# Feed-forward middle sweeps: ordering of the vector engine's product and maximum over the shared output buffer, and the `maxed` semaphore's counts

A Trainium2 kernel in raw Bass, reviewed for correctness before it was run.

## The reference

~~~python
import numpy as np
import jax
import jax.numpy as jnp
def _softmax(x, axis=-1):
    return jax.nn.softmax(x, axis=axis)
def _gelu(x):
    return jax.nn.gelu(x, approximate=True)
def _silu(x):
    return jax.nn.silu(x)
def _sigmoid(x):
    return jax.nn.sigmoid(x)
def _layernorm(x, axis=-1, eps=1e-05):
    m = jnp.mean(x, axis=axis, keepdims=True)
    v = jnp.var(x, axis=axis, keepdims=True)
    return (x - m) / jnp.sqrt(v + eps)
def _scatter_add(tgt, idx, src, axis=0):
    return tgt.at[idx].add(src)
def _segment_sum(src, seg, n):
    return jax.ops.segment_sum(src, seg, n)
kernel_name = 'mk_decoder_postln_d1_seqx_r4_6a3bc6'
def setup_inputs(seed: int=0):
    np.random.seed(seed)
    _w = jnp.asarray
    def _rec_inputs():
        import jax
        import jax.numpy as jnp
        _rk = jax.random.key(seed)
        x = -0.0002928 + 1 * jax.random.normal(jax.random.fold_in(_rk, 1), (64, 128, 256), jnp.float32)
        _lenS = 128 - jax.random.randint(jax.random.fold_in(_rk, 7), (64,), 0, max(1, 128 // 4) + 1, jnp.int32)
        _lenS2 = 128 - jax.random.randint(jax.random.fold_in(_rk, 8), (64,), 0, max(1, 128 // 4) + 1, jnp.int32)
        _ctx_1024P = jax.random.normal(jax.random.fold_in(_rk, 11), (64, 16, 256), jnp.float32)
        _ctx_1024c = jax.random.dirichlet(jax.random.fold_in(_rk, 511), 0.3 * jnp.ones((16,), jnp.float32), (64, 128))
        _ctx_1024t = jnp.einsum('bsk,bkd->bsd', _ctx_1024c, _ctx_1024P)
        _ctx_1024t = _ctx_1024t * jax.lax.rsqrt(jnp.mean(jnp.square(_ctx_1024t)) + 1e-12) * 0.953939
        ctx_1024 = -1.39393e-06 + 0.999914 * (_ctx_1024t + 0.3 * jax.random.normal(jax.random.fold_in(_rk, 611), (64, 128, 256), jnp.float32))
        return (x, ctx_1024)
    x, ctx_1024 = _rec_inputs()
    def _L0_attn_setup():
        import jax, jax.numpy as jnp
        import numpy as np
        B, S, D, H = (4, 512, 256, 16)
        HD = D // H
        LB = 0.0
        EPS = 1e-05
        key = jax.random.key(seed)
        ks = jax.random.split(key, 8)
        s = 1.0 / np.sqrt(D)
        W = lambda k: jax.random.normal(k, (D, D), jnp.float32) * s
        return {'x': jax.random.normal(ks[0], (B, S, D), jnp.float32), 'Wq': W(ks[1]), 'Wk': W(ks[2]), 'Wv': W(ks[3]), 'Wf': W(ks[4]), 'bf': jnp.zeros((D,), jnp.float32), 'Wg': W(ks[5]), 'Wout': W(ks[6]), 'gamma': jnp.ones((D,), jnp.float32), 'beta': jnp.zeros((D,), jnp.float32)}
    _L0_attn_all = _L0_attn_setup()
    _L0_attn_in = {k: v for k, v in _L0_attn_all.items() if k in ('Wq', 'Wk', 'Wv', 'Wf', 'bf', 'Wg', 'Wout', 'gamma', 'beta')}
    del _L0_attn_all
    def _L0_xattn_setup():
        import jax, jax.numpy as jnp
        import numpy as np
        import math
        EMBED_DIM = 256
        NUM_HEADS = 16
        HEAD_DIM = EMBED_DIM // NUM_HEADS
        SCALE = math.sqrt(HEAD_DIM)
        key = jax.random.key(seed)
        ks = jax.random.split(key, 12)
        B, S, D = (2, 512, EMBED_DIM)
        s = 1.0 / math.sqrt(D)
        return {'query': jax.random.normal(ks[0], (B, S, D), jnp.float32), 'key': jax.random.normal(ks[1], (B, S, D), jnp.float32), 'value': jax.random.normal(ks[2], (B, S, D), jnp.float32), 'Wq': jax.random.normal(ks[3], (D, D), jnp.float32) * s, 'bq': jax.random.normal(ks[4], (D,), jnp.float32) * 0.01, 'Wk': jax.random.normal(ks[5], (D, D), jnp.float32) * s, 'bk': jax.random.normal(ks[6], (D,), jnp.float32) * 0.01, 'Wv': jax.random.normal(ks[7], (D, D), jnp.float32) * s, 'bv': jax.random.normal(ks[8], (D,), jnp.float32) * 0.01, 'Wo': jax.random.normal(ks[9], (D, D), jnp.float32) * s, 'bo': jax.random.normal(ks[10], (D,), jnp.float32) * 0.01}
    _L0_xattn_all = _L0_xattn_setup()
    _L0_xattn_in = {k: v for k, v in _L0_xattn_all.items() if k in ('Wq', 'bq', 'Wk', 'bk', 'Wv', 'bv', 'Wo', 'bo')}
    del _L0_xattn_all
    def _L0_ffn_setup():
        import jax, jax.numpy as jnp
        import numpy as np
        BLOCK = 32
        W_BITS = 4
        ACT_BITS = 16
        def act_qdq(x):
            qmax = 2.0 ** (ACT_BITS - 1) - 1.0
            scale = jnp.maximum(jnp.max(jnp.abs(x)) / qmax, 1e-12)
            return jnp.clip(jnp.round(x / scale), -qmax - 1.0, qmax) * scale
        def fixed_qdq_u16(x):
            scale = 1.0 / 65536.0
            return jnp.clip(jnp.round(x / scale), 0.0, 65535.0) * scale
        def lpbq_dequant(w):
            O, I = w.shape
            qmax = 2.0 ** (W_BITS - 1) - 1.0
            wb = w.reshape(O, I // BLOCK, BLOCK)
            s = jnp.maximum(jnp.max(jnp.abs(wb), axis=-1, keepdims=True) / qmax, 1e-12)
            wq = jnp.clip(jnp.round(wb / s), -qmax - 1.0, qmax) * s
            return wq.reshape(O, I)
        key = jax.random.key(seed)
        k1, k2, k3, k4 = jax.random.split(key, 4)
        B, S, H, I = (2, 1024, 256, 768)
        x = jax.random.normal(k1, (B, S, H), jnp.float32)
        w_gate = jax.random.normal(k2, (I, H), jnp.float32) * 0.02
        w_up = jax.random.normal(k3, (I, H), jnp.float32) * 0.02
        w_down = jax.random.normal(k4, (H, I), jnp.float32) * 0.02
        return {'x': x, 'w_gate': w_gate, 'w_up': w_up, 'w_down': w_down}
    _L0_ffn_all = _L0_ffn_setup()
    _L0_ffn_in = {k: v for k, v in _L0_ffn_all.items() if k in ('w_gate', 'w_up', 'w_down')}
    del _L0_ffn_all
    return {'x': x, 'ctx_1024': ctx_1024, 'L0_attn_Wq': _L0_attn_in['Wq'], 'L0_attn_Wk': _L0_attn_in['Wk'], 'L0_attn_Wv': _L0_attn_in['Wv'], 'L0_attn_Wf': _L0_attn_in['Wf'], 'L0_attn_bf': _L0_attn_in['bf'], 'L0_attn_Wg': _L0_attn_in['Wg'], 'L0_attn_Wout': _L0_attn_in['Wout'], 'L0_attn_gamma': _L0_attn_in['gamma'], 'L0_attn_beta': _L0_attn_in['beta'], 'L0_xattn_Wq': _L0_xattn_in['Wq'], 'L0_xattn_bq': _L0_xattn_in['bq'], 'L0_xattn_Wk': _L0_xattn_in['Wk'], 'L0_xattn_bk': _L0_xattn_in['bk'], 'L0_xattn_Wv': _L0_xattn_in['Wv'], 'L0_xattn_bv': _L0_xattn_in['bv'], 'L0_xattn_Wo': _L0_xattn_in['Wo'], 'L0_xattn_bo': _L0_xattn_in['bo'], 'L0_ffn_w_gate': _L0_ffn_in['w_gate'], 'L0_ffn_w_up': _L0_ffn_in['w_up'], 'L0_ffn_w_down': _L0_ffn_in['w_down']}
def reference(x, ctx_1024, L0_attn_Wq, L0_attn_Wk, L0_attn_Wv, L0_attn_Wf, L0_attn_bf, L0_attn_Wg, L0_attn_Wout, L0_attn_gamma, L0_attn_beta, L0_xattn_Wq, L0_xattn_bq, L0_xattn_Wk, L0_xattn_bk, L0_xattn_Wv, L0_xattn_bv, L0_xattn_Wo, L0_xattn_bo, L0_ffn_w_gate, L0_ffn_w_up, L0_ffn_w_down):
    import jax
    import jax.numpy as jnp
    def _L0_attn_ref(x, Wq, Wk, Wv, Wf, bf, Wg, Wout, gamma, beta):
        import jax, jax.numpy as jnp
        import numpy as np
        B, S, D, H = (4, 512, 256, 16)
        HD = D // H
        LB = 0.0
        EPS = 1e-05
        b, s, d = x.shape
        q = (x @ Wq).reshape(b, s, H, HD)
        k = (x @ Wk).reshape(b, s, H, HD)
        v = (x @ Wv).reshape(b, s, H, HD)
        fg = jax.nn.sigmoid(x @ Wf + bf).reshape(b, s, H, HD)
        fg = LB + (1.0 - LB) * fg
        qs, ks_, vs, gs = (jnp.moveaxis(t, 1, 0) for t in (q, k, v, fg))
        def step(state, inp):
            qt, kt, vt, gt = inp
            state = state * gt[..., None] + vt[..., None] * kt[..., None, :]
            out_t = jnp.einsum('bhij,bhj->bhi', state, qt)
            return (state, out_t)
        state0 = jnp.zeros((b, H, HD, HD), x.dtype)
        _, outs = jax.lax.scan(step, state0, (qs, ks_, vs, gs))
        out = jnp.moveaxis(outs, 0, 1).reshape(b, s, d)
        mu = out.mean(-1, keepdims=True)
        var = out.var(-1, keepdims=True)
        out = (out - mu) * jax.lax.rsqrt(var + EPS) * gamma + beta
        out = out * jax.nn.silu(x @ Wg)
        return out @ Wout
    def _L0_xattn_ref(query, key, value, Wq, bq, Wk, bk, Wv, bv, Wo, bo):
        import jax, jax.numpy as jnp
        import numpy as np
        import math
        EMBED_DIM = 256
        NUM_HEADS = 16
        HEAD_DIM = EMBED_DIM // NUM_HEADS
        SCALE = math.sqrt(HEAD_DIM)
        B, S, D = query.shape
        H, Hd = (NUM_HEADS, HEAD_DIM)
        def proj(x, W, b):
            return (x @ W.T + b).reshape(B, S, H, Hd).transpose(0, 2, 1, 3)
        Q = proj(query, Wq, bq)
        K = proj(key, Wk, bk)
        V = proj(value, Wv, bv)
        scores = jnp.einsum('bhqd,bhkd->bhqk', Q, K) / SCALE
        attn = jax.nn.softmax(scores, axis=-1)
        out = jnp.einsum('bhqk,bhkd->bhqd', attn, V)
        out = out.transpose(0, 2, 1, 3).reshape(B, S, D)
        return out @ Wo.T + bo
    def _L0_ffn_ref(x, w_gate, w_up, w_down):
        import jax, jax.numpy as jnp
        import numpy as np
        BLOCK = 32
        W_BITS = 4
        ACT_BITS = 16
        def act_qdq(x):
            qmax = 2.0 ** (ACT_BITS - 1) - 1.0
            scale = jnp.maximum(jnp.max(jnp.abs(x)) / qmax, 1e-12)
            return jnp.clip(jnp.round(x / scale), -qmax - 1.0, qmax) * scale
        def fixed_qdq_u16(x):
            scale = 1.0 / 65536.0
            return jnp.clip(jnp.round(x / scale), 0.0, 65535.0) * scale
        def lpbq_dequant(w):
            O, I = w.shape
            qmax = 2.0 ** (W_BITS - 1) - 1.0
            wb = w.reshape(O, I // BLOCK, BLOCK)
            s = jnp.maximum(jnp.max(jnp.abs(wb), axis=-1, keepdims=True) / qmax, 1e-12)
            wq = jnp.clip(jnp.round(wb / s), -qmax - 1.0, qmax) * s
            return wq.reshape(O, I)
        x = act_qdq(x)
        up = act_qdq(x @ lpbq_dequant(w_up).T)
        gate = act_qdq(x @ lpbq_dequant(w_gate).T)
        sig = fixed_qdq_u16(jax.nn.sigmoid(gate))
        gate = act_qdq(gate * sig)
        o = act_qdq(gate * up)
        return o @ lpbq_dequant(w_down).T
    x = _layernorm(x + _L0_attn_ref(x, L0_attn_Wq, L0_attn_Wk, L0_attn_Wv, L0_attn_Wf, L0_attn_bf, L0_attn_Wg, L0_attn_Wout, L0_attn_gamma, L0_attn_beta), axis=-1)
    x = _layernorm(x + _L0_xattn_ref(x, ctx_1024, ctx_1024, L0_xattn_Wq, L0_xattn_bq, L0_xattn_Wk, L0_xattn_bk, L0_xattn_Wv, L0_xattn_bv, L0_xattn_Wo, L0_xattn_bo), axis=-1)
    x = _layernorm(x + _L0_ffn_ref(x, L0_ffn_w_gate, L0_ffn_w_up, L0_ffn_w_down), axis=-1)
    return x
_drawn_inputs = setup_inputs
def setup_inputs(seed=0):
    import zlib
    import numpy as np
    out = dict(_drawn_inputs(seed))
    spreads = {'L0_attn_bf': (0.0, 0.497), 'L0_attn_gamma': (1.0, 0.2), 'L0_attn_beta': (0.0, 0.1)}
    factors = {'L0_xattn_bq': 27.777, 'L0_xattn_bk': 64.0, 'L0_xattn_bv': 6.8, 'L0_xattn_bo': 6.248}
    for name, (base, spread) in spreads.items():
        noise = np.random.default_rng([zlib.crc32(name.encode()), seed]).standard_normal(out[name].shape)
        drawn = base * np.exp(spread * noise) if base else spread * noise
        out[name] = jnp.asarray(drawn.astype(out[name].dtype))
    for name, factor in factors.items():
        out[name] = (out[name] * factor).astype(out[name].dtype)
    return out
~~~

## The kernel before

This version failed with a data race:

~~~text
RaceCondition: Single-core race (core 0)
WRITE(s2_out) without proper synchronization with prior op READ(s2_out) which is DVE instruction #2422, but this WRITE is only synchronized with DVE instructions through #2421.
Prior Instruction I-5037 : DVE TensorReduce out=[dt.float32@ff_topg_set:R[DVE_tmp_5040][[32, 128], [1, 1]]] in=[dt.float32@s2_out_set:[[3072, 128], [1, 1536]]] op=AluOpType.max axis=AxisListType.X apply_absolute_value=True  update:S[s2_maxed]++1
Current Instruction I-5030 : DVE TensorTensor wait:S[s2_stored0]>=R[DVE_tmp_5027] out=[dt.float32@s2_out_set:[[3072, 128], [1, 1536]]] in=[dt.int16@s2_whole_set:[[3072, 128], [1, 1536]], dt.uint16@s2_other_set:[[3072, 128], [1, 1536]]] op=AluOpType.mult  update:S[s2_prod]++1
~~~

Parts that the change does not touch are left out, as marked.

~~~python
from contextlib import ExitStack
import concourse.bass as bass
from concourse import mybir
ALU = mybir.AluOpType
ACT = mybir.ActivationFunctionType
AX = mybir.AxisListType
F32 = mybir.dt.float32
F16 = mybir.dt.float16
BF16 = mybir.dt.bfloat16
I16 = mybir.dt.int16
U16 = mybir.dt.uint16
RMAX = bass.bass_isa.ReduceOp.max
P = 128
B, S, D = 64, 128, 256
H, HD = 16, 16
KC = D // P
HALF = 2
HH = H // HALF
FF = 768
FC = FF // P
QBLOCK = 32
EPS = 1e-5
MAGIC = 12582912.0
MAGIC16 = 192.0
QMAX = 32767.0
TINY = 1e-12
SIG_TOP = 65535.0 / 65536.0
# ... lines 28 to 41 left out
def setup_block(nc, t, w):
    with ExitStack() as ctx:
        def sb(name, shape, dt=F32):
            return ctx.enter_context(nc.sbuf_tensor(name, shape, dt))
        def sem(name):
            return ctx.enter_context(nc.semaphore(name))
        XW = ["xq", "xk", "xv", "xo"]
# ... lines 49 to 51 left out
        NB_U, NB_D = D // QBLOCK, FF // QBLOCK
# ... lines 53 to 61 left out
        tps = [ctx.enter_context(nc.psum_tensor(f"setup_ps{i}", [P, 512], F32)) for i in range(2)]
# ... lines 63 to 69 left out
        NT = 16 // 4 + 2 * FC * KC // 4 + KC * FC // 4
        with nc.Block() as block:
# ... lines 72 to 98 left out
            def _(dve):
                V = nc.vector
# ... lines 101 to 164 left out
            def _(pe):
                T = nc.tensor
# ... lines 167 to 191 left out
def recurrence_block(nc, t, x_d, o_d):
    T = 8
    NB = S // T
    XS = 4
    R = 4
    KV_POOL = (5,)
    KV_VECTOR = [h for h in range(HH) if h not in KV_POOL]
    NPJ = 4
    IJ = HD * HD
    KEPT = HH - 1
    with ExitStack() as ctx:
        def sb(name, shape, dt=F32):
            return ctx.enter_context(nc.sbuf_tensor(name, shape, dt))
        def sem(name):
            return ctx.enter_context(nc.semaphore(name))
# ... lines 207 to 213 left out
        tp = [ctx.enter_context(nc.psum_tensor(f"rec_tp{i}", [P, 512], F32)) for i in range(2)]
        pj = [ctx.enter_context(nc.psum_tensor(f"rec_pj{i}", [P, 512], F32)) for i in range(NPJ)]
# ... lines 216 to 229 left out
        CR = 2
# ... lines 231 to 245 left out
        with nc.Block() as block:
# ... lines 247 to 275 left out
            def _(pe):
                E = nc.tensor
# ... lines 278 to 302 left out
            def _(act):
                A = nc.scalar
# ... lines 305 to 359 left out
            def _(dve):
                V = nc.vector
# ... lines 362 to 389 left out
            def _(pool):
                G = nc.gpsimd
# ... lines 392 to 403 left out
def attention_block(nc, t, x_d, ctx_d, o_d):
    NP = B // 2
    CR = 2
    NV, NG = 4, 2
    with ExitStack() as ctx:
        def sb(name, shape, dt=F32):
            return ctx.enter_context(nc.sbuf_tensor(name, shape, dt))
        def sem(name):
            return ctx.enter_context(nc.semaphore(name))
        def bank(name):
            return ctx.enter_context(nc.psum_tensor(name, [P, 512], F32))
# ... lines 415 to 448 left out
        SB = [bank("bank_s0"), bank("bank_s1")]
        TB = [bank("bank_t0"), bank("bank_t1")]
        F2H = F2[:, 0:64].bitcast(BF16)
        BAV = BA[:, 0:H * (HD + 1)].rearrange("p (h c) -> p h c", h=H)
# ... lines 453 to 467 left out
        with nc.Block() as block:
# ... lines 469 to 481 left out
            def _(pe):
                T = nc.tensor
# ... lines 484 to 548 left out
                def step(p, s, before, front, attn):
# ... lines 550 to 563 left out
                    if attn:
                        pe.wait_ge(q["q_maskv"], NV * KC * p)
                        pe.wait_ge(q["q_maskg"], NG * KC * p)
                        pe.wait_ge(q["q_maska"], (HH - NV - NG) * KC * p)
                        pe.wait_ge(q["k_ready"], 2 * p)
                        scores(n0, so, 0)
# ... lines 570 to 602 left out
            def _(act):
                A = nc.scalar
# ... lines 605 to 618 left out
                def step(p, s, before, front, attn):
# ... lines 620 to 625 left out
                    if attn:
                        act.wait_ge(q["q_flat"], 2 * p)
                        for kc in range(KC):
                            for v in range(NV + NG, HH):
                                A.activation(qm[:, 1 - s, kc, :, v], qT[:, kc].rearrange("p (b n) -> p b n", b=2), ACT.Copy,
                                             scale=t["own"][:, v:v + 1]).then_inc(q["q_maska"], 1)
# ... lines 632 to 656 left out
                    if front:
                        act.wait_ge(q["q_made"], p + 1)
                        wait_if(act, q["q_maskv"], NV * KC * p)
                        wait_if(act, q["q_maskg"], NG * KC * p)
                        for kc in range(KC):
                            A.activation(qT[:, kc], F1[:, kc * 2 * P:(kc + 1) * 2 * P], ACT.Identity,
# ... lines 663 to 665 left out
            def _(dve):
                V = nc.vector
                dve.sem_inc(q["s_taken"], CR)
                dve.sem_inc(q["res2_ready"], 1)
                KF, KA = 5, 6
# ... lines 671 to 767 left out
            def _(pool):
                G = nc.gpsimd
# ... lines 770 to 772 left out
                def step(p, s, before, front, attn):
# ... lines 774 to 783 left out
                    if front:
                        pool.wait_ge(q["q_flat"], 2 * p + 2)
                        pool.sem_inc(q["masks_seen"], 1)
                        for kc in range(KC):
                            for v in range(NV, NV + NG):
                                G.tensor_scalar(qm[:, s, kc, :, v], qT[:, kc].rearrange("p (b n) -> p b n", b=2),
                                                t["own"][:, v:v + 1], 0.0, ALU.mult, ALU.add).then_inc(q["q_maskg"], 1)
# ... lines 791 to 794 left out
def feedforward_block(nc, t, g_d, u_d, out_d):
    TOK = 512
    NT = B * S // TOK
    BT = TOK // S
    HC = FC // 2
    NG = 2 * NT
    W = HC * TOK
    I_MULT = 65536.0
    with ExitStack() as ctx:
        def sb(name, shape, dt=F32):
            return ctx.enter_context(nc.sbuf_tensor(name, shape, dt))
        def sem(name):
            return ctx.enter_context(nc.semaphore(name))
        top = sb("ff_top", [P, 2 * FC, NT])
        topg = sb("ff_topg", [P, NG])
        topr = sb("ff_topr", [P, 2 * FC])
        top1 = sb("ff_top1", [P, 2])
# ... lines 812 to 815 left out
        xq = early.enter_context(nc.sbuf_tensor("ff_xq", [P, NT, 2, KC, TOK], F16))
# ... lines 817 to 819 left out
        banks = [ctx.enter_context(nc.psum_tensor(f"ff_bank{i}", [P, 512], F32)) for i in range(6)]
        turnb = [ctx.enter_context(nc.psum_tensor(f"ff_turn{i}", [P, 1024], F16)) for i in range(2)]
# ... lines 822 to 829 left out
        with ExitStack() as c1:
            xi = c1.enter_context(nc.sbuf_tensor("s1_whole", [P, 2, BT * D], I16))
            xh = c1.enter_context(nc.sbuf_tensor("s1_high", [P, 2, BT * D], F16))
            xl = c1.enter_context(nc.sbuf_tensor("s1_low", [P, 2, BT * D], F16))
            q = {n: c1.enter_context(nc.semaphore("s1_" + n)) for n in
                 "part all vchain whole high low turned kept made maxed".split()}
            with nc.Block() as block:
                @block.vector
                def _(dve):
                    V = nc.vector
                    v = Chain(dve, q["vchain"])
                    v.did(V.tensor_reduce(top1[:, 0:1], t["x2_top"][:], AX.X, ALU.max))
                    v.wait()
                    dve.sem_inc(q["part"], 1)
                    dve.wait_ge(q["all"], 1)
                    v.did(V.tensor_scalar(one(S_X), topa[:, 0:1], 1.0 / QMAX, TINY, ALU.mult, ALU.max))
                    v.wait()
                    v.did(V.reciprocal(one(R_X), one(S_X)))
                    v.wait()
                    dve.sem_inc(q["maxed"], 6)
                    def whole(n, s):
                        V.tensor_scalar(xi[:, s], t["x2"][:, bass.ds(n * BT, BT), :].rearrange("p b d -> p (b d)"),
                                        one(R_X), None, ALU.mult).then_inc(q["whole"], 1)
                    def low(n, s):
                        dve.wait_ge(q["high"], n + 1)
                        dve.wait_ge(q["turned"], 2 * n + 2)
                        V.tensor_tensor(xl[:, s], xi[:, s], xh[:, s], ALU.subtract).then_inc(q["low"], 1)
                    def maxima(n, u, ahead):
                        for k in range(2 * FC):
                            dve.wait_ge(q["made"], n * 2 * FC + k + 1)
                            V.tensor_reduce(top[:, k, bass.ds(n, 1)], banks[k % 6][:], AX.X, ALU.max,
                                            apply_absolute_value=True).then_inc(q["maxed"], 1)
                            if ahead and k == 1:
                                whole(n + 2, u)
                            if ahead and k == 5:
                                low(n + 2, u)
                    whole(0, 0)
                    whole(1, 1)
                    low(0, 0)
                    low(1, 1)
                    with dve.Fori(0, (NT - 2) // 2) as j:
                        for u in range(2):
                            maxima(2 * j + u, u, True)
                    maxima(NT - 2, 0, False)
                    maxima(NT - 1, 1, False)
                    dve.wait_ge(q["maxed"], 6 + NT * 2 * FC)
                    v.did(V.tensor_reduce(topr[:], top[:], AX.X, ALU.max))
                    v.wait()
                    v.did(V.tensor_tensor(topr[:], topr[:], t["top_u"][:], ALU.mult))
                    v.wait()
                    v.did(V.tensor_reduce(top1[:], topr.rearrange("p (a c) -> p a c", a=2), AX.X, ALU.max))
                    v.wait()
                    dve.sem_inc(q["part"], 1)
                    dve.wait_ge(q["all"], 2)
                    v.did(V.tensor_scalar(topa[:], topa[:], one(S_X), 1.0 / QMAX, ALU.mult, ALU.mult))
                    v.wait()
                    v.did(V.tensor_scalar(sc[:, S_U:S_G + 1], topa[:], TINY, None, ALU.max))
                    v.wait()
                    v.did(V.reciprocal(sc[:, R_U:R_G + 1], sc[:, S_U:S_G + 1]))
                    v.wait()
                    for a in range(2):
                        v.did(V.tensor_scalar(cf[:, a * FC:(a + 1) * FC], t["top_u"][:, a * FC:(a + 1) * FC],
                                              one(S_X), one(R_U + a), ALU.mult, ALU.mult))
                    v.wait()
                @block.gpsimd
                def _(pool):
                    pool.wait_ge(q["part"], 1)
                    nc.gpsimd.partition_all_reduce(topa[:, 0:1], top1[:, 0:1], P, RMAX).then_inc(q["all"], 1)
                    pool.wait_ge(q["part"], 2)
                    nc.gpsimd.partition_all_reduce(topa[:], top1[:], P, RMAX).then_inc(q["all"], 1)
                @block.tensor
                def _(pe):
                    T = nc.tensor
                    pe.sem_inc(q["turned"], 4)
                    def turn(n, s):
                        pe.wait_ge(q["low"], n + 1)
                        for part, src in ((0, xh), (1, xl)):
                            pe.wait_ge(q["kept"], 2 * n + part + 1)
                            for kc in range(KC):
                                for b in range(BT):
                                    m = T.transpose(turnb[part][:, (kc * BT + b) * P:(kc * BT + b + 1) * P],
                                                    src[:, s, b * D + kc * P:b * D + (kc + 1) * P], t["ident_h"][:])
                            m.then_inc(q["turned"], 1)
                    def products(n):
                        pe.wait_ge(q["kept"], 2 + 2 * n + 2)
                        tile = xq[:, bass.ds(n, 1)].rearrange("p a h k n -> p (a h) k n")
                        for k in range(2 * FC):
                            pe.wait_ge(q["maxed"], n * 2 * FC + k + 1)
                            chunk_products(T, banks[k % 6], k // FC, k % FC, tile, q["made"])
                    turn(0, 0)
                    with pe.Fori(0, NT // 2 - 1) as j:
                        for u in range(2):
                            turn(2 * j + u + 1, (u + 1) % 2)
                            products(2 * j + u)
                    turn(NT - 1, 1)
                    products(NT - 2)
                    products(NT - 1)
                @block.scalar
                def _(act):
                    A = nc.scalar
                    act.sem_inc(q["kept"], 2)
                    def high(n, s):
                        act.wait_ge(q["whole"], n + 1)
                        act.wait_ge(q["turned"], 2 * n + 1)
                        A.activation(xh[:, s], xi[:, s], ACT.Copy).then_inc(q["high"], 1)
                    def keep(n):
                        for part in range(2):
                            act.wait_ge(q["turned"], 4 + 2 * n + part + 1)
                            A.activation(xq[:, bass.ds(n, 1), part].rearrange("p a k n -> p (a k n)"),
                                         turnb[part][:], ACT.Copy).then_inc(q["kept"], 1)
                    high(0, 0)
                    high(1, 1)
                    with act.Fori(0, (NT - 2) // 2) as j:
                        for u in range(2):
                            keep(2 * j + u)
                            high(2 * j + u + 2, u)
                    keep(NT - 2)
                    keep(NT - 1)
        def middle_sweep(name, a, scratch, pre):
            with ExitStack() as c2:
                def sb2(nm, shape, dt=F32):
                    return c2.enter_context(nc.sbuf_tensor(name + nm, shape, dt))
                whole = sb2("whole", [P, 2, W], I16)
                other = sb2("other", [P, 2, W], I16 if pre else U16)
                src = sb2("in" if pre else "sigmoid", [P, 2, W])
                ob = sb2("out", [P, 2, W])
                q = {n_: c2.enter_context(nc.semaphore(name + n_)) for n_ in
                     "made rounded sourced fixed prod maxed chain part all seen".split()}
                loaded, stored = ([c2.enter_context(nc.semaphore(f"{name}{n_}{i}")) for i in range(2)]
                                  for n_ in ("loaded", "stored"))
                with nc.Block() as block:
                    @block.tensor
                    def _(pe):
                        with pe.Fori(0, NT) as n:
                            tile = xq[:, bass.ds(n, 1)].rearrange("p a h k n -> p (a h) k n")
                            for c in range(FC):
                                pe.wait_ge(q["rounded"], n * FC + c + 1)
                                chunk_products(nc.tensor, banks[c], a, c, tile, q["made"])
                    @block.scalar
                    def _(act):
                        A = nc.scalar
                        act.sem_inc(q["rounded"], FC)
                        act.sem_inc(q["prod"], 2)
                        act.sem_inc(q["fixed"], 2)
                        def rounds(n, s):
                            act.wait_ge(q["prod"], 2 * n + s + 1)
                            for k in range(HC):
                                c = s * HC + k
                                act.wait_ge(q["made"], n * FC + c + 1)
                                A.activation(whole[:, s, k * TOK:(k + 1) * TOK], banks[c][:], ACT.Copy,
                                             scale=cf[:, a * FC + c:a * FC + c + 1]).then_inc(q["rounded"], 1)
                        def sigmoid(n, s):
                            act.wait_ge(q["rounded"], FC + n * FC + (s + 1) * HC)
                            act.wait_ge(q["fixed"], 2 * n + s + 1)
                            A.activation(src[:, s], whole[:, s], ACT.Sigmoid, scale=one(S_G)).then_inc(q["sourced"], 1)
                        with act.Fori(0, NT) as n:
                            rounds(n, 0)
                            rounds(n, 1)
                            if not pre:
                                sigmoid(n, 0)
                                sigmoid(n, 1)
                    @block.gpsimd
                    def _(pool):
                        G = nc.gpsimd
                        with pool.Fori(0, NT) as n:
                            for s in range(2):
                                if pre:
                                    pool.wait_ge(loaded[s], 16 * (n + 1))
                                else:
                                    pool.wait_ge(q["sourced"], 2 * n + s + 1)
                                pool.wait_ge(q["prod"], 2 * n + s + 1)
                                pool.sem_inc(q["seen"], 1)
                                G.tensor_scalar(other[:, s], src[:, s], one(K_2) if pre else I_MULT, 0.0,
                                                ALU.mult, ALU.add).then_inc(q["fixed"], 1)
                        pool.wait_ge(q["part"], 1)
                        nc.gpsimd.partition_all_reduce(topa[:, 0:1], top1[:, 0:1], P, RMAX).then_inc(q["all"], 1)
                    @block.vector
                    def _(dve):
                        V = nc.vector
                        def product(n, s):
                            dve.wait_ge(q["fixed"], 2 + 2 * n + s + 1)
                            if pre:
                                dve.wait_ge(q["rounded"], FC + n * FC + (s + 1) * HC)
                            dve.wait_ge(stored[s], 16 * (n + 1))
                            V.tensor_tensor(ob[:, s], whole[:, s], other[:, s], ALU.mult).then_inc(q["prod"], 1)
                        def largest(n, s):
                            dve.wait_ge(q["prod"], 2 + 2 * n + s + 1)
                            V.tensor_reduce(topg[:, bass.ds(2 * n + s, 1)], ob[:, s],
                                            AX.X, ALU.max, apply_absolute_value=True).then_inc(q["maxed"], 1)
                        with dve.Fori(0, NT) as n:
                            product(n, 0)
                            product(n, 1)
                            largest(n, 0)
                            largest(n, 1)
                        dve.wait_ge(q["maxed"], NG)
                        v = Chain(dve, q["chain"])
                        v.did(V.tensor_reduce(top1[:, 0:1], topg[:], AX.X, ALU.max))
                        v.wait()
                        dve.sem_inc(q["part"], 1)
                        dve.wait_ge(q["all"], 1)
                        if not pre:
                            v.did(V.tensor_scalar(topa[:, 1:2], topa[:, 0:1], one(S_G), 1.0 / (I_MULT * QMAX), ALU.mult, ALU.mult))
                            v.wait()
                            v.did(V.tensor_scalar(one(S_2), topa[:, 1:2], TINY, None, ALU.max))
                            v.wait()
                            v.did(V.reciprocal(one(R_2), one(S_2)))
                            v.wait()
                            v.did(V.tensor_scalar(one(K_2), one(R_2), one(S_G), 1.0 / I_MULT, ALU.mult, ALU.mult))
                            v.wait()
                        else:
                            v.did(V.tensor_scalar(one(K_O), one(S_U), one(S_2), None, ALU.mult))
                            v.wait()
                            v.did(V.tensor_scalar(topa[:, 1:2], topa[:, 0:1], one(K_O), 1.0 / QMAX, ALU.mult, ALU.mult))
                            v.wait()
                            v.did(V.tensor_scalar(one(S_UO), topa[:, 1:2], TINY, None, ALU.max))
                            v.wait()
                            v.did(V.reciprocal(one(R_O), one(S_UO)))
                            v.wait()
                            v.did(V.tensor_scalar(one(K_O), one(K_O), one(R_O), None, ALU.mult))
                            v.wait()
                            v.did(V.tensor_scalar(t["top_d"][:], t["top_d"][:], one(S_UO), None, ALU.mult))
                            v.wait()
                    @block.sync
                    def _(sp):
                        for s in range(2):
                            sp.sem_inc(stored[s], 16)
                        def part(d, n, s):
                            return d[bass.ds(n, 1), :, s * W:(s + 1) * W].rearrange("a p n -> (a p) n")
                        def load(n, s):
                            sp.dma_start(src[:, s], part(scratch[0], n, s)).then_inc(loaded[s], 16)
                        def store(n, s):
                            sp.wait_ge(q["prod"], 2 + 2 * n + s + 1)
                            sp.dma_start(part(scratch[1], n, s), ob[:, s]).then_inc(stored[s], 16)
                        if pre:
                            load(0, 0)
                            load(0, 1)
                        with sp.Fori(0, NT - 1) as n:
                            for s in range(2):
                                if pre:
                                    sp.wait_ge(q["fixed"], 2 + 2 * n + s + 1)
                                    load(n + 1, s)
                                store(n, s)
                        store(NT - 1, 0)
                        store(NT - 1, 1)
                        for s in range(2):
                            sp.wait_ge(q["maxed"], NG)
                            sp.wait_ge(stored[s], 16 + 16 * NT)
        middle_sweep("s2_", 1, (None, g_d), False)
        middle_sweep("s3_", 0, (g_d, u_d), True)
        early.close()
        with ExitStack() as c4:
            def sb4(nm, shape, dt=F32):
                return c4.enter_context(nc.sbuf_tensor("s4_" + nm, shape, dt))
            WT = FC * TOK
            pin = sb4("in", [P, 2, WT])
            whole = sb4("whole", [P, 2, WT], I16)
            hi = sb4("high", [P, 2, WT], F16)
            lo = sb4("low", [P, 2, WT], F16)
            y = sb4("y", [P, 2, BT * D])
            st = sb4("st", [P, 2, BT, 6])
            mv = sb4("mv", [P, 2, BT, 2])
            rs = sb4("rs", [P, 2, BT])
            nb = sb4("nb", [P, 2, BT])
            ob = sb4("out", [P, 2, BT, D])
            q = {n_: c4.enter_context(nc.semaphore("s4_" + n_)) for n_ in
                 "whole high low made scaled added var rstd shift outs chain".split()}
            loaded, stored = ([c4.enter_context(nc.semaphore(f"s4_{n_}{i}")) for i in range(2)]
                              for n_ in ("loaded", "stored"))
            halves = (slice(0, WT // 2), slice(WT // 2, WT))
            with nc.Block() as block:
                @block.sync
                def _(sp):
                    for s in range(2):
                        sp.sem_inc(stored[s], 16)
                    def load(n, s):
                        sp.dma_start(pin[:, s], u_d[bass.ds(n, 1)].rearrange("a p n -> (a p) n")).then_inc(loaded[s], 16)
                    def store(n, s):
                        sp.wait_ge(q["outs"], BT + BT * (n + 1))
                        sp.dma_start(out_d[bass.ds(n * BT, BT)].rearrange("b t d -> t b d"), ob[:, s]).then_inc(stored[s], 16)
                    load(0, 0)
                    load(1, 1)
                    for n in (0, 1):
                        sp.wait_ge(q["whole"], n + 1)
                        load(n + 2, n)
                    with sp.Fori(0, NT // 2 - 2) as j:
                        for u in range(2):
                            sp.wait_ge(q["whole"], 2 * j + u + 3)
                            load(2 * j + u + 4, u)
                            store(2 * j + u, u)
                    for n in range(NT - 4, NT):
                        store(n, n % 2)
                    for s in range(2):
                        sp.wait_ge(stored[s], 16 + 8 * NT)
                @block.scalar
                def _(act):
                    A = nc.scalar
                    act.sem_inc(q["outs"], BT)
                    def high(n, u):
                        act.wait_ge(q["whole"], n + 1)
                        act.wait_ge(q["made"], 2 * n + 2)
                        for h in halves:
                            A.activation(hi[:, u, h], whole[:, u, h], ACT.Copy).then_inc(q["high"], 1)
                    def normed(n, s, before):
                        act.wait_ge(stored[s], 16 * (before + 1))
                        act.wait_ge(q["shift"], n + 1)
                        for b in range(BT):
                            A.activation(ob[:, s, b], y[:, s, b * D:(b + 1) * D], ACT.Identity, bias=nb[:, s, b:b + 1],
                                         scale=rs[:, s, b:b + 1]).then_inc(q["outs"], 1)
                    high(0, 0)
                    high(1, 1)
                    with act.Fori(0, NT // 2 - 1) as j:
                        for u in range(2):
                            normed(2 * j + u, u, j)
                            high(2 * j + u + 2, u)
                    normed(NT - 2, 0, NT // 2 - 1)
                    normed(NT - 1, 1, NT // 2 - 1)
                @block.tensor
                def _(pe):
                    T = nc.tensor
                    pe.sem_inc(q["made"], 4)
                    with pe.Fori(0, NT // 2) as j:
                        for u in range(2):
                            n = 2 * j + u
                            pe.wait_ge(q["low"], 4 + 2 * n + 2)
                            for b in range(BT):
                                bank_ = banks[2 * u + b // 2][:, b % 2 * D:(b % 2 + 1) * D]
                                if b % 2 == 0:
                                    pe.wait_ge(q["scaled"], 2 * n + b // 2 + 1)
                                i = 0
                                for c in range(FC):
                                    at = slice(c * TOK + b * S, c * TOK + (b + 1) * S)
                                    for xp, wp in ((hi, "w_dh"), (hi, "w_dl"), (lo, "w_dh")):
                                        m = T.matmul(bank_, xp[:, u, at], t[wp][:, c * D:(c + 1) * D],
                                                     start=(i == 0), stop=(i == 3 * FC - 1))
                                        i += 1
                                if b % 2 == 1:
                                    m.then_inc(q["made"], 1)
                @block.gpsimd
                def _(pool):
                    G = nc.gpsimd
                    def add(n, s):
                        pool.wait_ge(q["scaled"], 4 + 2 * n + 2)
                        G.tensor_tensor(y[:, s], y[:, s], t["x2"][:, bass.ds(n * BT, BT), :].rearrange("p b d -> p (b d)"),
                                        ALU.add).then_inc(q["added"], 1)
                    def power(n, s):
                        pool.wait_ge(q["var"], n + 1)
                        G.tensor_tensor(rs[:, s], mv[:, s, :, 1], t["half_pow"][:, 0:BT], ALU.pow).then_inc(q["rstd"], 1)
                    add(0, 0)
                    with pool.Fori(0, NT // 2 - 1) as j:
                        for u in range(2):
                            add(2 * j + u + 1, 1 - u)
                            power(2 * j + u, u)
                    add(NT - 1, 1)
                    power(NT - 2, 0)
                    power(NT - 1, 1)
                @block.vector
                def _(dve):
                    V = nc.vector
                    dve.sem_inc(q["scaled"], 4)
                    dve.sem_inc(q["low"], 4)
                    PER = 2 * BT
                    def rounded(n, s, before):
                        dve.wait_ge(loaded[s], 16 * (before + 1))
                        V.tensor_scalar(whole[:, s], pin[:, s], one(K_O), None, ALU.mult).then_inc(q["whole"], 1)
                    def low(n, s):
                        for i, h in enumerate(halves):
                            dve.wait_ge(q["high"], 2 * n + i + 1)
                            V.tensor_tensor(lo[:, s, h], whole[:, s, h], hi[:, s, h], ALU.subtract).then_inc(q["low"], 1)
                    def scaled(n, s):
                        wait_if(dve, q["outs"], BT * n)
                        for i in range(2):
                            dve.wait_ge(q["made"], 4 + 2 * n + i + 1)
                            V.tensor_tensor(y[:, s, i * 2 * D:(i + 1) * 2 * D].rearrange("p (b d) -> p b d", b=2),
                                            banks[2 * s + i].rearrange("p (b d) -> p b d", b=2),
                                            t["top_d"][:].unsqueeze(1).to_broadcast([P, 2, D]), ALU.mult).then_inc(q["scaled"], 1)
                    def stats(n, s):
                        c = Chain(dve, q["chain"], n * PER)
                        dve.wait_ge(q["added"], n + 1)
                        for b in range(BT):
                            c.did(V.bn_stats(st[:, s, b], y[:, s, b * D:(b + 1) * D]))
                        c.wait_apart(t["stats_seen"])
                        for b in range(BT):
                            c.did(V.bn_aggr(mv[:, s, b], st[:, s, b]))
                        c.wait()
                        assert c.n == PER
                        V.tensor_scalar(mv[:, s, :, 1], mv[:, s, :, 1], EPS, None, ALU.add).then_inc(q["var"], 1)
                    def shift(n, s):
                        dve.wait_ge(q["rstd"], n + 1)
                        V.scalar_tensor_tensor(nb[:, s], mv[:, s, :, 0], -1.0, rs[:, s], ALU.mult,
                                               ALU.mult).then_inc(q["shift"], 1)
                    def step(n, s, before, first=False, ahead=True):
                        scaled(n, s)
                        if ahead:
                            rounded(n + 2, s, before + 1)
                        stats(n, s)
                        if ahead:
                            low(n + 2, s)
                        shift(n, s)
                    rounded(0, 0, 0)
                    rounded(1, 1, 0)
                    low(0, 0)
                    low(1, 1)
                    with dve.Fori(0, NT // 2 - 1) as j:
                        for u in range(2):
                            step(2 * j + u, u, j)
                    step(NT - 2, 0, 0, ahead=False)
                    step(NT - 1, 1, 0, ahead=False)
def decoder_layer(nc, x_d, ctx_d, w, out_d):
    with ExitStack() as ctx:
        def sb(name, shape, dt=F32):
            return ctx.enter_context(nc.sbuf_tensor(name, shape, dt))
        NT = B * S // 512
        stats_seen = ctx.enter_context(nc.semaphore("stats_seen"))
        o_d = nc.dram_tensor("rec_scratch", (B, S, D), F32).ap()
        g_d = nc.dram_tensor("gate_scratch", (NT, P, FC * 512), F32).ap()
        u_d = nc.dram_tensor("product_scratch", (NT, P, FC * 512), F32).ap()
        t = {
            "ident": sb("ident", [P, P]), "ident_b": sb("ident_b", [P, P], BF16), "ident_h": sb("ident_h", [P, P], F16),
            "half_pow": sb("half_pow", [P, 4]), "stats_seen": stats_seen,
            "w_uh": sb("w_uh", [P, KC * 2 * FC * P], F16), "w_ul": sb("w_ul", [P, KC * 2 * FC * P], F16),
            "w_dh": sb("w_dh", [P, FC * D], F16), "w_dl": sb("w_dl", [P, FC * D], F16),
# ... lines 1251 to 1253 left out
        with ExitStack() as early:
            def se(name, shape, dt=F32):
                return early.enter_context(nc.sbuf_tensor(name, shape, dt))
# ... lines 1257 to 1272 left out
NAMES = {
# ... lines 1274 to 1279 left out
def kernel(**inputs):
# ... lines 1281 to 1285 left out
    for short, name in {"x": "x", "ctx": "ctx_1024", **NAMES}.items():
        a = np.ascontiguousarray(inputs[name])
        arrays[f"in_{short}"] = a
        aps[short] = nc.dram_tensor(f"in_{short}", a.shape, mybir.dt.from_np(a.dtype), kind="ExternalInput").ap()
    out = nc.dram_tensor("out_0", (B, S, D), F32, kind="ExternalOutput").ap()
# ... lines 1291 to 1294 left out
~~~

## The change

The two middle sweeps of the feed-forward block multiply two quantised tiles into `ob`, store the result to a DRAM scratch and reduce it to a per-tile absolute maximum in `topg`. The change makes each `product(n, s)` wait until the maximum of the previous trip on the same half has been read, using the `maxed` semaphore. `maxed` is primed with 2 so that the first trip passes, and the end waits on the vector and sync engines move from `NG` to `2 + NG`.

~~~diff
--- before.py
+++ after.py
@@ -1009,20 +1009,22 @@
                         def product(n, s):
                             dve.wait_ge(q["fixed"], 2 + 2 * n + s + 1)
                             if pre:
                                 dve.wait_ge(q["rounded"], FC + n * FC + (s + 1) * HC)
+                            dve.wait_ge(q["maxed"], 2 * n + s + 1)
                             dve.wait_ge(stored[s], 16 * (n + 1))
                             V.tensor_tensor(ob[:, s], whole[:, s], other[:, s], ALU.mult).then_inc(q["prod"], 1)
                         def largest(n, s):
                             dve.wait_ge(q["prod"], 2 + 2 * n + s + 1)
                             V.tensor_reduce(topg[:, bass.ds(2 * n + s, 1)], ob[:, s],
                                             AX.X, ALU.max, apply_absolute_value=True).then_inc(q["maxed"], 1)
+                        dve.sem_inc(q["maxed"], 2)
                         with dve.Fori(0, NT) as n:
                             product(n, 0)
                             product(n, 1)
                             largest(n, 0)
                             largest(n, 1)
-                        dve.wait_ge(q["maxed"], NG)
+                        dve.wait_ge(q["maxed"], 2 + NG)
                         v = Chain(dve, q["chain"])
                         v.did(V.tensor_reduce(top1[:, 0:1], topg[:], AX.X, ALU.max))
                         v.wait()
                         dve.sem_inc(q["part"], 1)
@@ -1071,9 +1073,9 @@
                                 store(n, s)
                         store(NT - 1, 0)
                         store(NT - 1, 1)
                         for s in range(2):
-                            sp.wait_ge(q["maxed"], NG)
+                            sp.wait_ge(q["maxed"], 2 + NG)
                             sp.wait_ge(stored[s], 16 + 16 * NT)
         middle_sweep("s2_", 1, (None, g_d), False)
         middle_sweep("s3_", 0, (g_d, u_d), True)
         early.close()
~~~

## The check

The check is the build for the chip, then a run in the instruction-level simulator with its race detector on. The run must end, and the outputs must be finite and agree with the reference within bounds. The ways it can end:

A. it passes
B. a data race: two accesses to the same memory (SBUF, PSUM or DRAM) that nothing orders, a PSUM bank conflict among them
C. a semaphore race: a wait that different increments can meet, or an increment or clear that is not ordered with a wait and can change what the wait sees
D. deadlock or hang: instructions wait on each other for ever, whether the build finds the cycle, the simulator stops, or the run times out
E. NaN or inf turns up in an output or on the way
F. wrong values: finite, but they differ from the reference by more than the check allows
G. a read of memory that was never written or still holds another tile's data, or an access out of bounds
H. the build refuses the kernel: no space, an operand or instruction that the hardware rules do not allow, or a check of the builder such as low-precision accumulation
I. the chip stops the program with an error

## The review, before the run

The changed wait comes first, then the rest of the sweeps, then the final block, which the failing run never reached.

**`ob` in `middle_sweep`.** DVE writes it in `product`; `largest` and the store DMA read it.
- The new wait is `dve.wait_ge(q["maxed"], 2 * n + s + 1)`. `largest(n-1, s)` brings `maxed` to 2 + 2(n-1) + s + 1 = 2n + s + 1, which is exact.
- Trip 0 needs 1 and 2, and `dve.sem_inc(q["maxed"], 2)` supplies them.
- The awaited reduce is earlier in the same queue, so no cycle arises.
- Final value: 2 + 32 = 34 = `2 + NG`, on both DVE and SP. This closes the reported race.
- The store is covered by `stored[s] >= 16 * (n + 1)`, with one DMA in flight per semaphore.

**Other sweep buffers, safe.**
- Banks: `rounded >= n*FC + c + 1`, primed with 6, matches ACT's read in the previous trip.
- `whole` and `other`: `prod >= 2n + s + 1`, primed with 2, matches `product(n-1, s)`.
- `src`: in s2, `fixed >= 2n + s + 1` guards the sigmoid's rewrite. In s3, SP waits for `fixed` before `load(n + 1, s)`.
- `topg`: each trip writes its own column, and the final reduce follows `maxed >= 34`.
- `g_d` and `u_d`: SP waits for `stored[s]` = 16 + 256 before the block ends.
- Both sweeps progress: every wait names earlier work, and s3's loads run one trip ahead.

Shapes, dtypes and scalars in the sweeps are unchanged. The earlier version already built and ran into trip 1 of s2.

**Final block (s4), the place that deserves the least trust.** Buffer reuse is counted properly: `whole`, `hi`, `lo`, `y`, the banks, and `pin` by `whole >= n + 1`. The order within each queue is the problem.

DVE's `step(0)` runs `scaled(0)`, `rounded(2)`, `stats(0)`, `low(2)`, `shift(0)`.

*Cycle 1, DVE and ACT.*
- `low(2)` waits `dve.wait_ge(q["high"], 2 * n + i + 1)`, which is `high >= 5`.
- `high` is not primed. `high(0, 0)` and `high(1, 1)` give 2 each, so it stands at 4. The fifth increment belongs to `high(2, 0)`.
- ACT's loop runs `normed(2 * j + u, u, j)` before `high(2 * j + u + 2, u)`. `normed(0)` waits `shift >= 1`, and `shift` is not primed either.
- `shift(0)` sits after `low(2)` in DVE's queue. DVE waits for ACT and ACT waits for DVE.

*Cycle 2, DVE and Pool.*
- `shift(0)` waits `rstd >= 1`, which comes from `power(0, 0)`.
- Pool runs `add(2 * j + u + 1, 1 - u)` first, so `add(1, 1)` precedes `power(0, 0)`.
- `add(1, 1)` waits `scaled >= 4 + 2 + 2 = 8`. The priming of 4 plus the two increments of `scaled(0)` gives 6. The next ones come from `step(1)`, after `shift(0)`.
- This cycle would hold even if the first were removed.

The other engines cannot release it. PE finishes tiles 0 and 1, then waits for `low >= 10` while `low` stands at 8. SP stops in `store(0, 0)` at `outs >= 8` with `outs` at 4. No other line increments `high`, `shift`, `rstd` or `scaled`. Each queue is in order, so no later instruction passes a blocked wait.

Nothing in s4 before that point looks like an earlier failure. `low(0)` is ordered through `whole` and `high`, the in-place add through `scaled`, the statistics through `added` and the chain. The two scaled halves read different PSUM banks from those PE is writing.

**Numerics.** The sweeps' fp32 products of integers follow the reference's rounding closely enough, but no output is reached to compare.

The change repairs what it targets. With s2 and s3 clean, the run should enter s4 and stop at its first step.

Chances: A 3%, B 4%, C 1%, D 89%, E 0.5%, F 1%, G 0.5%, H 0.5%, I 0.5%.

Forecast: D.

## The result

The version deadlocked.

~~~text
DeadlockException: Deadlock detected!
simulate(): machine quiescent with 10 timeline(s) still parked — deadlock:
  core 0 I-5526: parked on SemWait { wait: SyncWait { sync_type: semaphore, id: 223, ant_name: Some("s4_shift"), wait_mode: sem_ge_reg, wait_value: None, wait_reg: Some("Activation_tmp_5523") }, receive_overhead_ns: 8 }
  core 0 I-5527: parked on DeviceAcquire { device: Engine { engine: Activation, component: WAIT_STAGE }, role: OTHER, parts: DeviceParts { mask: 65535, mode: 0 } }
  core 0 I-5528: parked on DeviceAcquire { device: Engine { engine: Activation, component: WAIT_STAGE }, role: OTHER, parts: DeviceParts { mask: 65535, mode: 0 } }
  core 0 I-5529: parked on DeviceAcquire { device: Engine { engine: Activation, component: WAIT_STAGE }, role: OTHER, parts: DeviceParts { mask: 65535, mode: 0 } }
  core 0 I-5531: parked on DeviceAcquire { device: Engine { engine: Activation, component: WAIT_STAGE }, role: OTHER, parts: DeviceParts { mask: 65535, mode: 0 } }
  core 0 I-5588: parked on SemWait { wait: SyncWait { sync_type: semaphore, id: 217, ant_name: Some("s4_low"), wait_mode: sem_ge_reg, wait_value: None, wait_reg: Some("PE_tmp_5584") }, receive_overhead_ns: 12 }
  core 0 I-5877: parked on SemWait { wait: SyncWait { sync_type: semaphore, id: 216, ant_name: Some("s4_high"), wait_mode: sem_ge_reg, wait_value: None, wait_reg: Some("DVE_tmp_5874") }, receive_overhead_ns: 7 }
  core 0 I-5879: parked on DeviceAcquire { device: Engine { engine: DVE, component: WAIT_STAGE }, role: OTHER, parts: DeviceParts { mask: 65535, mode: 0 } }
  core 0 I-6184: parked on SemWait { wait: SyncWait { sync_type: semaphore, id: 224, ant_name: Some("s4_outs"), wait_mode: sem_ge_reg, wait_value: None, wait_reg: Some("SP_tmp_5458") }, receive_overhead_ns: 0 }
  core 0 I-6195: parked on SemWait { wait: SyncWait { sync_type: semaphore, id: 219, ant_name: Some("s4_scaled"), wait_mode: sem_ge_reg, wait_value: None, wait_reg: Some("Pool_tmp_5767") }, receive_overhead_ns: 8 }
  Core 0: DVE waits for ACT, ACT waits for DVE.
  The program has branches, so an instruction said to be still to come may never run.
  Core 0: DVE is stuck at I-5877 (TensorTensor, kernel.py:1199): s4_high (Sem216) is 4 and must be >= 5. ACT I-5540 (Activation, kernel.py:1133) would add 1, but comes 6 instructions after I-5526, where ACT is stuck; 3 more instructions would add to it.
[cut]
~~~

## The repair

A later version passed the same check. Against the failing version:

~~~diff
--- before.py
+++ after.py
@@ -1135,20 +1135,20 @@
                         act.wait_ge(stored[s], 16 * (before + 1))
                         act.wait_ge(q["shift"], n + 1)
                         for b in range(BT):
                             A.activation(ob[:, s, b], y[:, s, b * D:(b + 1) * D], ACT.Identity, bias=nb[:, s, b:b + 1],
                                          scale=rs[:, s, b:b + 1]).then_inc(q["outs"], 1)
                     high(0, 0)
                     high(1, 1)
                     with act.Fori(0, NT // 2 - 1) as j:
                         for u in range(2):
+                            high(2 * j + u + 2, u)
                             normed(2 * j + u, u, j)
-                            high(2 * j + u + 2, u)
                     normed(NT - 2, 0, NT // 2 - 1)
                     normed(NT - 1, 1, NT // 2 - 1)
                 @block.tensor
                 def _(pe):
                     T = nc.tensor
                     pe.sem_inc(q["made"], 4)
                     with pe.Fori(0, NT // 2) as j:
                         for u in range(2):
                             n = 2 * j + u
@@ -1170,26 +1170,22 @@
                 def _(pool):
                     G = nc.gpsimd
                     def add(n, s):
                         pool.wait_ge(q["scaled"], 4 + 2 * n + 2)
                         G.tensor_tensor(y[:, s], y[:, s], t["x2"][:, bass.ds(n * BT, BT), :].rearrange("p b d -> p (b d)"),
                                         ALU.add).then_inc(q["added"], 1)
                     def power(n, s):
                         pool.wait_ge(q["var"], n + 1)
                         G.tensor_tensor(rs[:, s], mv[:, s, :, 1], t["half_pow"][:, 0:BT], ALU.pow).then_inc(q["rstd"], 1)
-                    add(0, 0)
-                    with pool.Fori(0, NT // 2 - 1) as j:
+                    with pool.Fori(0, NT // 2) as j:
                         for u in range(2):
-                            add(2 * j + u + 1, 1 - u)
+                            add(2 * j + u, u)
                             power(2 * j + u, u)
-                    add(NT - 1, 1)
-                    power(NT - 2, 0)
-                    power(NT - 1, 1)
                 @block.vector
                 def _(dve):
                     V = nc.vector
                     dve.sem_inc(q["scaled"], 4)
                     dve.sem_inc(q["low"], 4)
                     PER = 2 * BT
                     def rounded(n, s, before):
                         dve.wait_ge(loaded[s], 16 * (before + 1))
                         V.tensor_scalar(whole[:, s], pin[:, s], one(K_O), None, ALU.mult).then_inc(q["whole"], 1)
~~~

## Which parts matter

Each of these was run through the same check:

- only the part of the repair at lines 1144 to 1145 (from `normed(2 * j + u, u, j)`) of the failing version: deadlocked, as before
- only the part of the repair at lines 1179 to 1186 (from `add(0, 0)`) of the failing version: deadlocked, as before

## Why

The run stopped in the last block (s4), which the change does not touch. Every line involved stands unchanged in the version before, which ended earlier, in s2, on the race. The deadlocked run got through s2 and s3 with no race reported, so the `maxed` edit did its work.

**Order on each queue.**
- DVE's `step` runs `scaled(n, s)`, `rounded(n + 2, s, before + 1)`, `stats(n, s)`, `low(n + 2, s)`, `shift(n, s)`. So `low(2)` stands before `shift(0)`.
- ACT runs `high(0, 0)` and `high(1, 1)`. Its loop then takes `normed(2 * j + u, u, j)` before `high(2 * j + u + 2, u)`. So `normed(0)` stands before `high(2)`.
- Pool runs `add(0, 0)`, then `add(2 * j + u + 1, 1 - u)` before `power(2 * j + u, u)`. So `add(1)` stands before `power(0)`.

**Cycle 1, DVE and ACT.** `s4_high` is not primed, and the two early calls give 2 each, so it is 4. `low(2)` waits for 2·2 + 0 + 1 = 5. The tool prints the same: "s4_high (Sem216) is 4 and must be >= 5". The fifth increment belongs to `high(2)`, behind `normed(0)`. `normed(0)` waits `dve`'s `shift >= 1`, and `shift(0)` is behind the blocked `low(2)`. That is the message's "DVE waits for ACT, ACT waits for DVE."

**Cycle 2, DVE and Pool.** `shift(0)` waits `rstd >= 1`, which `power(0)` supplies. `power(0)` is behind `add(1)`, which waits `scaled >= 4 + 2 + 2 = 8`. The priming of 4 and `scaled(0)`'s two increments make 6. The next increments come from `step(1)`, after `shift(0)`. In the failing run Pool is already parked on `s4_scaled`, while DVE is held earlier, at `low(2)`.

PE, parked on `s4_low`, and SP, parked on `s4_outs`, are downstream. PE's third tile needs 10 where `low` is 8, and SP's first store needs 8 where `outs` is 4.

**The repair.** Putting `high` before `normed` breaks cycle 1. `high(2)` needs `whole >= 3`, from `rounded(2)`, which precedes `low(2)`. It also needs `made >= 6`, which is the priming of 4 and PE's first tile. Neither needs `shift`. Running Pool as `add(n)`, `power(n)` breaks cycle 2, because `power(0)` no longer stands behind a wait on `step(1)`. The new Pool loop still covers all 16 tiles.

Each part alone still deadlocked, so both are needed. By the counts, the ACT part alone leaves DVE at `shift(0)` and Pool at `add(1)`. The Pool part alone leaves DVE at `low(2)` and ACT at `normed(0)`. Both parts together passed. No wait was dropped or weakened, so this is a cure and not a silencing of the check.

The messages of the two partial runs are not printed, so where each of them stopped rests on the counting. The helpers `Chain` and `wait_if` are among the lines left out, but neither cycle depends on them.

## On a chip

It would hang on a chip too: the waits are real semaphore waits, and the increments that would meet them stand behind the blocked instructions. The Trainium skill's PSUM page says that the ScalarE, VectorE and GpSimdE queues are strict FIFO, so `high(2)` or `power(0)` could not overtake the blocked instruction. The skill's page on debugging hangs lists an unsatisfiable set of semaphore waits among the kernel-level causes of a hang; no chip run is shown.

## The review in hindsight

The forecast was right, and so was the cause. The deciding step was to carry on past the edited sweeps into the block that the earlier, racing run had never reached, and to set each engine's call order beside the unprimed semaphores: the wait `high >= 5` against a count of 4 follows from that, and the tool printed exactly those two numbers.

The review also found the second cycle and wrote "This cycle would hold even if the first were removed." The run with only the ACT part of the repair, which still deadlocked, bears that out. Its predictions of where PE and SP would stop match the semaphores on which they were parked, `s4_low` and `s4_outs`.

## What to carry to other kernels

When a fix removes an early failure, trace the later blocks as if they were new, since the run that failed early did not reach them. For a software pipeline over several in-order queues, write down each engine's call order in the first steady trip and compare each wait with the priming and the increments that stand ahead of it. Where work issued ahead for tile n + 1 or n + 2 stands in front of the instruction that releases tile n on another engine, check that its waits do not depend, through any queue, on that release; the passing version still runs `low(n + 2)` before `shift(n)`. After finding one cycle, remove it on paper and trace again: here there were two, and mending either alone still deadlocked.
